# A change to a kernel

A Trainium2 kernel in raw Bass. Each change is traced through the code before it is run; then its result is given, and at the end why.

## The inputs

From the reference program:

~~~python
kernel_name = 'mk_metaformer_d1_conv_nchw256_f18715'
_drawn_inputs = setup_inputs
def setup_inputs(seed: int = 0):
    np.random.seed(seed)
    _w = jnp.asarray
    def _rec_inputs():
        import jax
        import jax.numpy as jnp
        _gk = jax.random.key(seed)
        x = -0.000929 + 1 * jax.random.normal(jax.random.fold_in(_gk, 1), (1, 256, 64, 64), jnp.float32)
        return x
    x = _rec_inputs()
    def _L0_conv_setup():
        import jax, jax.numpy as jnp
        import numpy as np
        N_FEAT = 256
        NUM_HEADS = 8
        EPS = 1e-12
        def _l2norm(t):
            n = jnp.linalg.norm(t, axis=-1, keepdims=True)
            return t / jnp.maximum(n, EPS)
        key = jax.random.key(seed)
        k1, k2, k3 = jax.random.split(key, 3)
        b, c, h, w = (1, N_FEAT, 64, 64)
        x = jax.random.normal(k1, (b, c, h, w), dtype=jnp.float32)
        w_qkv = jax.random.normal(k2, (3 * c, c), dtype=jnp.float32) * (1.0 / np.sqrt(c))
        w_proj = jax.random.normal(k3, (c, c), dtype=jnp.float32) * (1.0 / np.sqrt(c))
        temperature = jnp.ones((NUM_HEADS, 1, 1), dtype=jnp.float32)
        return {'x': x, 'w_qkv': w_qkv, 'w_proj': w_proj, 'temperature': temperature}
    _L0_conv_all = _L0_conv_setup()
    _L0_conv_in = {k: v for k, v in _L0_conv_all.items() if k in ('w_qkv', 'w_proj', 'temperature', )}
    del _L0_conv_all
    def _L0_ffn_setup():
        import jax, jax.numpy as jnp
        import numpy as np
        N_EXPERTS = 8
        TOP_K = 2
        key = jax.random.key(seed)
        ks = jax.random.split(key, 5)
        B, T, C, E, H = (8, 2048, 256, 8, 682)
        scale = 1.0 / np.sqrt(C)
        return {'x': jax.random.normal(ks[0], (B, T, C), dtype=jnp.float32), 'router_w': jax.random.normal(ks[1], (E, C), dtype=jnp.float32) * scale, 'w1': jax.random.normal(ks[2], (E, H, C), dtype=jnp.float32) * scale, 'w2': jax.random.normal(ks[3], (E, C, H), dtype=jnp.float32) * (1.0 / np.sqrt(H)), 'w3': jax.random.normal(ks[4], (E, H, C), dtype=jnp.float32) * scale}
    _L0_ffn_all = _L0_ffn_setup()
    _L0_ffn_in = {k: v for k, v in _L0_ffn_all.items() if k in ('router_w', 'w1', 'w2', 'w3', )}
    del _L0_ffn_all
    return {
        "x": x,
        "L0_conv_w_qkv": _L0_conv_in["w_qkv"],
        "L0_conv_w_proj": _L0_conv_in["w_proj"],
        "L0_conv_temperature": _L0_conv_in["temperature"],
        "L0_ffn_router_w": _L0_ffn_in["router_w"],
        "L0_ffn_w1": _L0_ffn_in["w1"],
        "L0_ffn_w2": _L0_ffn_in["w2"],
        "L0_ffn_w3": _L0_ffn_in["w3"],
    }
def setup_inputs(seed=0):
    import zlib
    import numpy as np
    out = dict(_drawn_inputs(seed))
    spreads = {'L0_conv_temperature': (1.0, 0.2)}
    factors = {}
    for name, (base, spread) in spreads.items():
        noise = np.random.default_rng([zlib.crc32(name.encode()), seed]).standard_normal(out[name].shape)
        drawn = base * np.exp(spread * noise) if base else spread * noise
        out[name] = jnp.asarray(drawn.astype(out[name].dtype))
    for name, factor in factors.items():
        out[name] = (out[name] * factor).astype(out[name].dtype)
    return out
~~~

## The kernel

This version passes the check below. Parts that the changes do not touch are left out, as marked.

~~~python
from contextlib import ExitStack
import concourse.bass as bass
from concourse import mybir
F32, F16, I32 = mybir.dt.float32, mybir.dt.float16, mybir.dt.int32
ACT = mybir.ActivationFunctionType
ALU = mybir.AluOpType
X = mybir.AxisListType.X
P = 128
C = 256
S = 4096
NH, D = 8, 32
CK = C // P
HALF = 4
W = 512
NW = S // W
NT = S // P
TW = W // P
E, H = 8, 682
HC = (H + P - 1) // P
HL = H - (HC - 1) * P
KR = 3 * D + 2
EPS_C, EPS_T, EPS_N = 1e-6, 1e-5, 1e-12
LO, HI = range(2)
R = S // C
RW = W // C
# ... lines 26 to 28 left out
def build(nc, x, wqkv, wproj, temp, rw, w1, w2, w3, out):
    x_v = x.rearrange("a (k p) h w -> p (a k) (h w)", p=P)
    out_v = out.rearrange("a (k p) h w -> p (a k) (h w)", p=P)
    with ExitStack() as ctx:
        def sb(name, shape, dt, c=ctx):
            return c.enter_context(nc.sbuf_tensor(name, shape, dt))
        def sem(name, c=ctx):
            return c.enter_context(nc.semaphore(name))
        ident = sb("ident", [P, P], F32)
        rwt = sb("rwt", [P, CK, E], F32)
        X1 = sb("X1", [P, NT, C], F32)
        ps = ctx.enter_context(nc.psum_tensor("ps", [P, 8, W], F32))
        with ExitStack() as ab:
            K8 = sb("K8", [P, NH, S], F16, ab)
            V = sb("V", [P, NT, C], F32, ab)
            Q8 = sb("Q8", [P, 2, HALF, W], F16, ab)
            QS = X1[:].rearrange("p t c -> p (t c)").bitcast(F16).rearrange("p (n a k w) -> p n a k w", n=NW, a=2, k=CK)
            wpt = sb("wpt", [P, CK, C], F32, ab)
            ones = sb("ones", [P, P], F32, ab)
            shh = sb("shh", [P, NH, 2], F16, ab)
            phase_a(nc, ab, sb, sem, ps, x_v, wqkv, wproj, temp, rw, ident, ones, rwt, wpt, K8, V, QS, shh, Q8, X1)
            phase_b(nc, sb, sem, ps, x_v, ident, ones, wpt, K8, V, QS, Q8, X1)
        phase_c(nc, sb, sem, ps, ident, rwt, X1, w1, w2, w3, out_v)
def phase_a(nc, ab, sb, sem, ps, x_v, wqkv, wproj, temp, rw, ident, ones, rwt, wpt, K8, V, QS, shh, Q8, X1):
    with ExitStack() as c:
# ... lines 54 to 65 left out
        x_in, w_in = sem("x_in", c), sem("w_in", c)
# ... lines 67 to 72 left out
        MEAN, VAR, QA, QB, NA, NB, VA, VB = range(8)
# ... lines 74 to 207 left out
def phase_b(nc, sb, sem, ps, x_v, ident, ones, wpt, K8, V, QS, Q8, X1):
    groups = group_plan()
    NG = len(groups)
    ACC, MISC = 6, 7
    with ExitStack() as c:
        NP = 3
# ... lines 214 to 218 left out
        O = sb("O", [P, TW, CK, HALF, D], F32, c)
        xres = sb("xres", [P, CK, W], F32, c)
        q_in, x_in = [sem(f"q_in{f}", c) for f in range(2)], sem("xr_in", c)
        scored, expd, pv_done = sem("scored", c), sem("expd", c), sem("pv_done", c)
        v_sum, g_sum, den_ps, den_rec, att_copied, att_ready, att_t = [sem(n, c) for n in ("v_sum", "g_sum", "den_ps", "den_rec", "att_copied", "att_ready", "att_t")]
        zeros, zeroed = sb("zeros", [P, W], F32, c), sem("zeroed", c)
# ... lines 225 to 241 left out
        VS = [len(steps(g)) for g in range(NG)]
        GS = [len(pool_steps(g)) for g in range(NG)]
        VH, GH = sum(VS), sum(GS)
        with nc.Block() as block:
            @block.sync
            def _(sp):
                def load_q(n, f):
                        for r, a in enumerate((1, 0, 1)):
                            for j in range(HALF):
                                sp.dma_start(Q8[r * D:(r + 1) * D, f, j, :],
                                             QS[j * D:(j + 1) * D, bass.ds(n, 1), a, f, :].rearrange("p b w -> p (b w)")).then_inc(q_in[f], 16)
                def load_x(at):
                    sp.dma_start(xres[:], x_v[:, :, bass.ds(at, W)]).then_inc(x_in, 16)
                load_q(0, 0)
                load_q(0, 1)
                load_x(0)
                with sp.Fori(0, NW - 1) as n:
                    chunk, at, added = sp.snap(n + 1), sp.snap((n + 1) * W), sp.snap(2 * n + 2)
                    read = [sp.snap(2 * NG * n + (f + 1) * NG) for f in range(2)]
                    for f in range(2):
                        sp.wait_ge(scored, read[f])
                        load_q(chunk, f)
                    sp.wait_ge(proj_ps, added)
                    load_x(at)
                sp.wait_ge(x_in, 16 * NW)
            def denominators(pe, n, f):
# ... lines 268 to 403 left out
def phase_c(nc, sb, sem, ps, ident, rwt, X1, w1, w2, w3, out_v):
    w1_v = w1.rearrange("(k p) e h -> p k e h", p=P)
    w3_v = w3.rearrange("(k p) e h -> p k e h", p=P)
    with ExitStack() as c:
        gates = sb("gates", [P, NT, E], F32, c)
        mean = sb("mean", [P, NT], F32, c)
        rs = sb("rs", [P, NT], F32, c)
        W1 = sb("W1", [P, CK, E, H], F32, c)
        W3 = sb("W3", [P, CK, E, H], F32, c)
        W2 = sb("W2", [P, E, HC, C], F32, c)
        w_in, wl = sem("w_inc", c), sem("wl", c)
        xt = sb("xt", [P, CK, P], F32, c)
        xhat = sb("xhat", [P, C], F32, c)
        route(nc, sb, sem, ps, ident, rwt, X1, gates, mean, rs, xt, xhat, W1, W2, W3, w1_v, w2, w3_v, w_in)
        sg = sb("sg", [P, H], F32, c)
        hh = sb("hh", [P, H], F32, c)
        hT = sb("hT", [P, HC, P], F32, c)
        fin = sb("fin", [P, C], F32, c)
        fo = sb("fo", [P, CK, P], F32, c)
        xn, t_ps, t_cp, h1_ps, h3_ps, sg_r, h_r, ht_ps, ht_cp, y_ps, fin_r, o_ps, o_cp, o_dma, yread, ones_ = [
            sem("c_" + n, c) for n in ("xn", "t_ps", "t_cp", "h1_ps", "h3_ps", "sg_r", "h_r", "ht_ps", "ht_cp", "y_ps", "fin_r", "o_ps", "o_cp", "o_dma", "yread", "ones")]
        A1, A3, AT, AY = 0, 2, 4, 6
        halves = [(0, W), (W, H)]
        rows = [P] * (HC - 1) + [HL]
        with nc.Block() as block:
            @block.vector
            def _(v):
                v.memset(fo[:, 0, 0:1], 0.0).then_inc(o_dma, 16)
                with v.Fori(0, NT) as t:
                    v.tensor_scalar(xhat[:], X1[:, bass.ds(t, 1), :].rearrange("p a c -> p (a c)"), mean[:, bass.ds(t, 1)], rs[:, bass.ds(t, 1)], ALU.subtract, ALU.mult).then_inc(xn, 1)
                    v.wait_ge(t_ps, t + 1)
                    v.tensor_copy(xt[:], ps[:, 7, 0:C].rearrange("p (k m) -> p k m", k=CK)).then_inc(t_cp, 1)
                    for e in range(E):
                        v.wait_ge(sg_r, E * t + e + 1)
                        v.wait_ge(h3_ps, E * t + e + 1)
                        for i, (a, b) in enumerate(halves):
                            m = v.scalar_tensor_tensor(hh[:, a:b], ps[:, A3 + i, 0:b - a], gates[:, bass.ds(t, 1), e], sg[:, a:b], ALU.mult, ALU.mult)
                            m.then_inc(h_r, 1)
                        v.wait_ge(ht_ps, E * t + e + 1)
                        v.tensor_copy(hT[:, 0:4], ps[:, AT].rearrange("p (k m) -> p k m", k=4)).then_inc(ht_cp, 1)
                        v.tensor_copy(hT[:, 4], ps[:, AT + 1, 0:P]).then_inc(ht_cp, 1)
                        v.tensor_copy(hT[0:HL, 5], ps[0:HL, AT + 1, P:2 * P]).then_inc(ht_cp, 1)
                    v.wait_ge(y_ps, t + 1)
                    v.tensor_tensor(fin[:], X1[:, bass.ds(t, 1), :].rearrange("p a c -> p (a c)"), ps[:, AY, 0:C], ALU.add).then_inc(fin_r, 1)
                    v.wait_ge(o_ps, t + 1)
                    v.wait_ge(o_dma, 16 * (t + 1))
                    v.tensor_copy(fo[:], ps[:, 7, C:2 * C].rearrange("p (k m) -> p k m", k=CK)).then_inc(o_cp, 1)
            @block.scalar
            def _(s):
                with s.Fori(0, NT) as t:
                    for e in range(E):
                        s.wait_ge(h1_ps, E * t + e + 1)
                        for i, (a, b) in enumerate(halves):
                            m = s.activation(sg[:, a:b], ps[:, A1 + i, 0:b - a], ACT.Silu)
                        m.then_inc(sg_r, 1)
                        s.wait_ge(h_r, 2 * (E * t + e + 1))
            @block.sync
            def _(sp):
                with sp.Fori(0, NT) as t:
                    at, ready = sp.snap(t * P), sp.snap(t + 1)
                    sp.wait_ge(o_cp, ready)
                    sp.dma_start(out_v[:, :, bass.ds(at, P)], fo[:]).then_inc(o_dma, 16)
                sp.wait_ge(o_dma, 16 * (NT + 1))
            @block.tensor
            def _(pe):
                with pe.Fori(0, NT) as t:
                    pe.wait_ge(xn, t + 1)
                    for k in range(CK):
                        m = pe.transpose(ps[:, 7, k * P:(k + 1) * P], xhat[:, k * P:(k + 1) * P], ident[:])
                    m.then_inc(t_ps, 1)
                    pe.wait_ge(t_cp, t + 1)
                    for e in range(E):
                        for bank, wt, s_ in ((A1, W1, h1_ps), (A3, W3, h3_ps)):
                            for i, (a, b) in enumerate(halves):
                                for k in range(CK):
                                    m = pe.matmul(ps[:, bank + i, 0:b - a], xt[:, k], wt[:, k, e, a:b], start=k == 0, stop=k == CK - 1)
                            m.then_inc(s_, 1)
                        pe.wait_ge(h_r, 2 * (E * t + e + 1))
                        for k in range(HC):
                            m = pe.transpose(ps[0:rows[k], AT + k // 4, (k % 4) * P:(k % 4 + 1) * P], hh[:, k * P:k * P + rows[k]], ident[:])
                        m.then_inc(ht_ps, 1)
                        pe.wait_ge(ht_cp, 3 * (E * t + e + 1))
                        for k in range(HC):
                            m = pe.matmul(ps[:, AY, 0:C], hT[0:rows[k], k], W2[0:rows[k], e, k, :], start=e == 0 and k == 0, stop=e == E - 1 and k == HC - 1)
                    m.then_inc(y_ps, 1)
                    pe.wait_ge(fin_r, t + 1)
                    for k in range(CK):
                        m = pe.transpose(ps[:, 7, C + k * P:C + (k + 1) * P], fin[:, k * P:(k + 1) * P], ident[:])
                    m.then_inc(o_ps, 1)
                    pe.wait_ge(o_cp, t + 1)
def route(nc, sb, sem, ps, ident, rwt, X1, gates, mean, rs, xt, xhat, W1, W2, W3, w1_v, w2, w3_v, w_in):
    with ExitStack() as c:
        st = sb("st", [P, NT, 6], F32, c)
        mv = sb("mv", [P, NT, 2], F32, c)
        lg = sb("lg", [P, NT, E], F32, c)
        pr = sb("pr", [P, NT, E], F32, c)
        m1 = sb("m1", [P, NT], F32, c)
        m2 = sb("m2", [P, NT], F32, c)
        mean2 = sb("mean2", [P, NT], F32, c)
        rev = sb("rev", [P, NT, E], F32, c)
        revi = sb("revi", [P, NT, E], I32, c)
        tmp = sb("tmp", [P, NT, E], F32, c)
        oh1 = sb("oh1", [P, NT, E], F32, c)
        oh2 = sb("oh2", [P, NT, E], F32, c)
        epst = sb("epst", [P, 1], F32, c)
        stat, var_r, std_r, xn, t_ps, t_cp, l_ps, l_cp, it, ex, mx, ch, eps_r = [sem("r_" + n, c) for n in (
            "stat", "var", "std", "xn", "t_ps", "t_cp", "l_ps", "l_cp", "it", "ex", "mx", "ch", "eps")]
        aggr = sem("r_aggr", c)
        B3 = [P, NT, E]
        with nc.Block() as block:
            @block.sync
            def _(sp):
                for e in range(E):
                    for k in range(CK):
                        sp.dma_start(W1[:, k, e, :], w1_v[:, k, e, :]).then_inc(w_in, 16)
                        sp.dma_start(W3[:, k, e, :], w3_v[:, k, e, :]).then_inc(w_in, 16)
                    sp.dma_start(W2[:, e, 0:HC - 1, :], w2[e, 0:(HC - 1) * P, :].rearrange("(k p) c -> p k c", p=P)).then_inc(w_in, 16)
                    sp.dma_start(W2[0:HL, e, HC - 1, :], w2[e, (HC - 1) * P:H, :]).then_inc(w_in, 16)
                sp.wait_ge(w_in, 16 * 6 * E)
            @block.gpsimd
            def _(g):
                g.iota(revi[:], pattern=[[0, NT], [-1, E]], base=E, channel_multiplier=0).then_inc(it, 1)
                g.memset(epst[:], EPS_T).then_inc(eps_r, 1)
            @block.vector
            def _(v):
                n_ch = [0]
                def chain(ins):
                    n_ch[0] += 1
                    ins.then_inc(ch, 1)
                    v.wait_ge(ch, n_ch[0])
# ... lines 534 to 539 left out
                v.tensor_copy(mean[:], mv[:, :, 0]).then_inc(var_r, 1)
                v.wait_ge(std_r, 1)
                chain(v.reciprocal(rs[:], rs[:]))
                with v.Fori(0, NT) as t:
                    v.tensor_scalar(xhat[:], X1[:, bass.ds(t, 1), :].rearrange("p a c -> p (a c)"), mean[:, bass.ds(t, 1)], rs[:, bass.ds(t, 1)], ALU.subtract, ALU.mult).then_inc(xn, 1)
                    v.wait_ge(t_ps, t + 1)
                    v.tensor_copy(xt[:], ps[:, 7, 0:C].rearrange("p (k m) -> p k m", k=CK)).then_inc(t_cp, 1)
                    v.wait_ge(l_ps, t + 1)
                    v.tensor_copy(lg[:, bass.ds(t, 1), :], ps[:, 6:7, 0:E]).then_inc(l_cp, 1)
                v.wait_ge(l_cp, NT)
                chain(v.tensor_reduce(m1[:], lg[:], X, ALU.max))
                chain(v.tensor_tensor(lg[:], lg[:], m1[:].rearrange("p (a b) -> p a b", b=1).broadcast_to(B3), ALU.subtract))
                v.memset(tmp[:, 0, 0:1], 0.0).then_inc(mx, 1)
                v.wait_ge(mx, 1)
                v.wait_ge(ex, 1)
                chain(v.tensor_reduce(m1[:], pr[:], X, ALU.add))
                chain(v.reciprocal(m1[:], m1[:]))
                chain(v.tensor_tensor(pr[:], pr[:], m1[:].rearrange("p (a b) -> p a b", b=1).broadcast_to(B3), ALU.mult))
                v.wait_ge(it, 1)
                chain(v.tensor_copy(rev[:], revi[:]))
                def pick(best, oh, probs):
                    chain(v.tensor_reduce(best[:], probs[:], X, ALU.max))
                    b = best[:].rearrange("p (a b) -> p a b", b=1).broadcast_to(B3)
                    chain(v.tensor_tensor(oh[:], probs[:], b, ALU.is_equal))
                    chain(v.tensor_tensor(oh[:], oh[:], rev[:], ALU.mult))
                    chain(v.tensor_reduce(mean2[:], oh[:], X, ALU.max))
                    chain(v.tensor_tensor(oh[:], rev[:], mean2[:].rearrange("p (a b) -> p a b", b=1).broadcast_to(B3), ALU.is_equal))
                pick(m1, oh1, pr)
                chain(v.tensor_scalar(tmp[:], oh1[:], -1.0, 1.0, ALU.mult, ALU.add))
                chain(v.tensor_tensor(tmp[:], tmp[:], pr[:], ALU.mult))
                chain(v.tensor_tensor(tmp[:], tmp[:], oh1[:], ALU.subtract))
                pick(m2, oh2, tmp)
                chain(v.tensor_tensor(mean2[:], m1[:], m2[:], ALU.add))
                chain(v.tensor_scalar(mean2[:], mean2[:], 1e-9, None, ALU.add))
                chain(v.reciprocal(mean2[:], mean2[:]))
                chain(v.tensor_tensor(oh1[:], oh1[:], oh2[:], ALU.add))
                chain(v.tensor_tensor(gates[:], oh1[:], pr[:], ALU.mult))
                chain(v.tensor_tensor(gates[:], gates[:], mean2[:].rearrange("p (a b) -> p a b", b=1).broadcast_to(B3), ALU.mult))
            @block.scalar
            def _(s):
                s.wait_ge(eps_r, 1)
                s.wait_ge(var_r, 1)
                s.activation(rs[:], mv[:, :, 1], ACT.Sqrt, bias=epst[:]).then_inc(std_r, 1)
                s.wait_ge(mx, 1)
                s.activation(pr[:], lg[:], ACT.Exp).then_inc(ex, 1)
            @block.tensor
            def _(pe):
                with pe.Fori(0, NT) as t:
                    pe.wait_ge(xn, t + 1)
                    for k in range(CK):
                        m = pe.transpose(ps[:, 7, k * P:(k + 1) * P], xhat[:, k * P:(k + 1) * P], ident[:])
                    m.then_inc(t_ps, 1)
                    pe.wait_ge(t_cp, t + 1)
                    for k in range(CK):
                        m = pe.matmul(ps[:, 6, 0:E], xt[:, k], rwt[:, k], start=k == 0, stop=k == CK - 1)
                    m.then_inc(l_ps, 1)
                    pe.wait_ge(l_cp, t + 1)
def kernel(**inputs):
# ... lines 598 to 612 left out
    for name, a in laid.items():
        a = np.ascontiguousarray(a)
        arrays[f"in_{name}"] = a
        args.append(nc.dram_tensor(f"in_{name}", a.shape, mybir.dt.from_np(a.dtype), kind="ExternalInput").ap())
    args.append(nc.dram_tensor("result", (1, C, 64, 64), F32, kind="ExternalOutput").ap())
# ... lines 618 to 621 left out
~~~

## The check

Each version is built for the chip and then run in the instruction-level simulator with its race detector on. The run must end, and the outputs must be finite and agree with the reference within bounds. A version can fail by a data race, a semaphore race, a deadlock, NaN or inf, wrong values, a read of memory that it has not written, or a refusal by the build. The simulator fills memory that was never written with NaN and refuses most reads of bytes that still belong to an earlier tile. The race detector takes semaphore waits and drains, with what follows from them, as order. Queue order serves between TensorE's matmuls and transposes, except in the row-tile case below; on another engine it does not order a compute instruction's write after an earlier compute instruction's read, whatever the distance. It also counts as data races, when nothing orders them, two engines on one PSUM bank and 32-partition quadrant, reads included; two matmuls from different row tiles of one tiling mode into one bank and quadrant; and two Pool instructions in which different Q7 cores both read or both write the same 16 partitions, the cores being counted from each operand's start partition. A wait on an engine's compute instruction covers its earlier compute instructions. Most reads of SBUF or PSUM bytes last written under another tensor's name are refused, padding included.

## Change 1, to the kernel above

~~~diff
--- before.py
+++ after.py
@@ -19,6 +19,8 @@
 HC = (H + P - 1) // P
 HL = H - (HC - 1) * P
 KR = 3 * D + 2
+NTS = (2 * S + E * (P - 1)) // P
+NS = (NTS + 1) * P
 EPS_C, EPS_T, EPS_N = 1e-6, 1e-5, 1e-12
 LO, HI = range(2)
 R = S // C
@@ -29,6 +31,8 @@
 def build(nc, x, wqkv, wproj, temp, rw, w1, w2, w3, out):
     x_v = x.rearrange("a (k p) h w -> p (a k) (h w)", p=P)
     out_v = out.rearrange("a (k p) h w -> p (a k) (h w)", p=P)
+    sorted_x = nc.dram_tensor("sorted_x", (NS, C), F32, kind="Internal").ap()
+    sorted_y = nc.dram_tensor("sorted_y", (NTS * P, C), F32, kind="Internal").ap()
     with ExitStack() as ctx:
         def sb(name, shape, dt, c=ctx):
             return c.enter_context(nc.sbuf_tensor(name, shape, dt))
@@ -47,8 +51,8 @@
             ones = sb("ones", [P, P], F32, ab)
             shh = sb("shh", [P, NH, 2], F16, ab)
             phase_a(nc, ab, sb, sem, ps, x_v, wqkv, wproj, temp, rw, ident, ones, rwt, wpt, K8, V, QS, shh, Q8, X1)
-            phase_b(nc, sb, sem, ps, x_v, ident, ones, wpt, K8, V, QS, Q8, X1)
-        phase_c(nc, sb, sem, ps, ident, rwt, X1, w1, w2, w3, out_v)
+            phase_b(nc, sb, sem, ps, x_v, ident, ones, wpt, K8, V, QS, Q8, X1, sorted_x)
+        phase_c(nc, sb, sem, ps, ident, rwt, X1, w1, w2, w3, sorted_x, sorted_y, out_v)
 def phase_a(nc, ab, sb, sem, ps, x_v, wqkv, wproj, temp, rw, ident, ones, rwt, wpt, K8, V, QS, shh, Q8, X1):
     with ExitStack() as c:
         work = sb("work", [P, 16, W], F32, c)
@@ -205,7 +209,7 @@
                         m.then_inc(v_ps, 1)
                     pe.wait_ge(v_ready, TW * (n + 1))
                     pe.wait_ge(n_std, 4 * (n + 1))
-def phase_b(nc, sb, sem, ps, x_v, ident, ones, wpt, K8, V, QS, Q8, X1):
+def phase_b(nc, sb, sem, ps, x_v, ident, ones, wpt, K8, V, QS, Q8, X1, sorted_x):
     groups = group_plan()
     NG = len(groups)
     ACC, MISC = 6, 7
@@ -221,7 +225,7 @@
         q_in, x_in = [sem(f"q_in{f}", c) for f in range(2)], sem("xr_in", c)
         scored, expd, pv_done = sem("scored", c), sem("expd", c), sem("pv_done", c)
         v_sum, g_sum, den_ps, den_rec, att_copied, att_ready, att_t = [sem(n, c) for n in ("v_sum", "g_sum", "den_ps", "den_rec", "att_copied", "att_ready", "att_t")]
-        zeros, zeroed = sb("zeros", [P, W], F32, c), sem("zeroed", c)
+        zeros, zeroed, cleared = sb("zeros", [P, W], F32, c), sem("zeroed", c), sem("cleared", c)
         proj_ps, x1_ready = sem("proj_ps", c), sem("x1_ready", c)
         def pool_takes(t, j):
             return j == HALF - 1
@@ -255,6 +259,9 @@
                 load_q(0, 0)
                 load_q(0, 1)
                 load_x(0)
+                sp.wait_ge(zeroed, 1)
+                for i in range(NTS + 1):
+                    sp.dma_start(sorted_x[i * P:(i + 1) * P, :], zeros[:, 0:C]).then_inc(cleared, 16)
                 with sp.Fori(0, NW - 1) as n:
                     chunk, at, added = sp.snap(n + 1), sp.snap((n + 1) * W), sp.snap(2 * n + 2)
                     read = [sp.snap(2 * NG * n + (f + 1) * NG) for f in range(2)]
@@ -264,6 +271,7 @@
                     sp.wait_ge(proj_ps, added)
                     load_x(at)
                 sp.wait_ge(x_in, 16 * NW)
+                sp.wait_ge(cleared, 16 * (NTS + 1))
             def denominators(pe, n, f):
                 pe.wait_ge(v_sum, (2 * n + f + 1) * VH)
                 pe.wait_ge(g_sum, (2 * n + f + 1) * GH)
@@ -401,129 +409,73 @@
                             else:
                                 g_.wait_ge(g_sum, base + k)
                                 g_.tensor_tensor(psums[:, 0], psums[:, 0], src, ALU.add).then_inc(g_sum, 1)
-def phase_c(nc, sb, sem, ps, ident, rwt, X1, w1, w2, w3, out_v):
-    w1_v = w1.rearrange("(k p) e h -> p k e h", p=P)
-    w3_v = w3.rearrange("(k p) e h -> p k e h", p=P)
+def phase_c(nc, sb, sem, ps, ident, rwt, X1, w1, w2, w3, sorted_x, sorted_y, out_v):
     with ExitStack() as c:
-        gates = sb("gates", [P, NT, E], F32, c)
-        mean = sb("mean", [P, NT], F32, c)
-        rs = sb("rs", [P, NT], F32, c)
-        W1 = sb("W1", [P, CK, E, H], F32, c)
-        W3 = sb("W3", [P, CK, E, H], F32, c)
+        gate = sb("gate", [P, 2, NT], F32, c)
+        slot = sb("slot", [P, 2, NT], I32, c)
+        expert = sb("expert", [1, NTS], I32, c)
+        W1 = sb("W1", [P, E, CK, H], F32, c)
+        W3 = sb("W3", [P, E, CK, H], F32, c)
         W2 = sb("W2", [P, E, HC, C], F32, c)
-        w_in, wl = sem("w_inc", c), sem("wl", c)
-        xt = sb("xt", [P, CK, P], F32, c)
-        xhat = sb("xhat", [P, C], F32, c)
-        route(nc, sb, sem, ps, ident, rwt, X1, gates, mean, rs, xt, xhat, W1, W2, W3, w1_v, w2, w3_v, w_in)
-        sg = sb("sg", [P, H], F32, c)
-        hh = sb("hh", [P, H], F32, c)
-        hT = sb("hT", [P, HC, P], F32, c)
-        fin = sb("fin", [P, C], F32, c)
-        fo = sb("fo", [P, CK, P], F32, c)
-        xn, t_ps, t_cp, h1_ps, h3_ps, sg_r, h_r, ht_ps, ht_cp, y_ps, fin_r, o_ps, o_cp, o_dma, yread, ones_ = [
-            sem("c_" + n, c) for n in ("xn", "t_ps", "t_cp", "h1_ps", "h3_ps", "sg_r", "h_r", "ht_ps", "ht_cp", "y_ps", "fin_r", "o_ps", "o_cp", "o_dma", "yread", "ones")]
-        A1, A3, AT, AY = 0, 2, 4, 6
-        halves = [(0, W), (W, H)]
-        rows = [P] * (HC - 1) + [HL]
-        with nc.Block() as block:
-            @block.vector
-            def _(v):
-                v.memset(fo[:, 0, 0:1], 0.0).then_inc(o_dma, 16)
-                with v.Fori(0, NT) as t:
-                    v.tensor_scalar(xhat[:], X1[:, bass.ds(t, 1), :].rearrange("p a c -> p (a c)"), mean[:, bass.ds(t, 1)], rs[:, bass.ds(t, 1)], ALU.subtract, ALU.mult).then_inc(xn, 1)
-                    v.wait_ge(t_ps, t + 1)
-                    v.tensor_copy(xt[:], ps[:, 7, 0:C].rearrange("p (k m) -> p k m", k=CK)).then_inc(t_cp, 1)
-                    for e in range(E):
-                        v.wait_ge(sg_r, E * t + e + 1)
-                        v.wait_ge(h3_ps, E * t + e + 1)
-                        for i, (a, b) in enumerate(halves):
-                            m = v.scalar_tensor_tensor(hh[:, a:b], ps[:, A3 + i, 0:b - a], gates[:, bass.ds(t, 1), e], sg[:, a:b], ALU.mult, ALU.mult)
-                            m.then_inc(h_r, 1)
-                        v.wait_ge(ht_ps, E * t + e + 1)
-                        v.tensor_copy(hT[:, 0:4], ps[:, AT].rearrange("p (k m) -> p k m", k=4)).then_inc(ht_cp, 1)
-                        v.tensor_copy(hT[:, 4], ps[:, AT + 1, 0:P]).then_inc(ht_cp, 1)
-                        v.tensor_copy(hT[0:HL, 5], ps[0:HL, AT + 1, P:2 * P]).then_inc(ht_cp, 1)
-                    v.wait_ge(y_ps, t + 1)
-                    v.tensor_tensor(fin[:], X1[:, bass.ds(t, 1), :].rearrange("p a c -> p (a c)"), ps[:, AY, 0:C], ALU.add).then_inc(fin_r, 1)
-                    v.wait_ge(o_ps, t + 1)
-                    v.wait_ge(o_dma, 16 * (t + 1))
-                    v.tensor_copy(fo[:], ps[:, 7, C:2 * C].rearrange("p (k m) -> p k m", k=CK)).then_inc(o_cp, 1)
-            @block.scalar
-            def _(s):
-                with s.Fori(0, NT) as t:
-                    for e in range(E):
-                        s.wait_ge(h1_ps, E * t + e + 1)
-                        for i, (a, b) in enumerate(halves):
-                            m = s.activation(sg[:, a:b], ps[:, A1 + i, 0:b - a], ACT.Silu)
-                        m.then_inc(sg_r, 1)
-                        s.wait_ge(h_r, 2 * (E * t + e + 1))
-            @block.sync
-            def _(sp):
-                with sp.Fori(0, NT) as t:
-                    at, ready = sp.snap(t * P), sp.snap(t + 1)
-                    sp.wait_ge(o_cp, ready)
-                    sp.dma_start(out_v[:, :, bass.ds(at, P)], fo[:]).then_inc(o_dma, 16)
-                sp.wait_ge(o_dma, 16 * (NT + 1))
-            @block.tensor
-            def _(pe):
-                with pe.Fori(0, NT) as t:
-                    pe.wait_ge(xn, t + 1)
-                    for k in range(CK):
-                        m = pe.transpose(ps[:, 7, k * P:(k + 1) * P], xhat[:, k * P:(k + 1) * P], ident[:])
-                    m.then_inc(t_ps, 1)
-                    pe.wait_ge(t_cp, t + 1)
-                    for e in range(E):
-                        for bank, wt, s_ in ((A1, W1, h1_ps), (A3, W3, h3_ps)):
-                            for i, (a, b) in enumerate(halves):
-                                for k in range(CK):
-                                    m = pe.matmul(ps[:, bank + i, 0:b - a], xt[:, k], wt[:, k, e, a:b], start=k == 0, stop=k == CK - 1)
-                            m.then_inc(s_, 1)
-                        pe.wait_ge(h_r, 2 * (E * t + e + 1))
-                        for k in range(HC):
-                            m = pe.transpose(ps[0:rows[k], AT + k // 4, (k % 4) * P:(k % 4 + 1) * P], hh[:, k * P:k * P + rows[k]], ident[:])
-                        m.then_inc(ht_ps, 1)
-                        pe.wait_ge(ht_cp, 3 * (E * t + e + 1))
-                        for k in range(HC):
-                            m = pe.matmul(ps[:, AY, 0:C], hT[0:rows[k], k], W2[0:rows[k], e, k, :], start=e == 0 and k == 0, stop=e == E - 1 and k == HC - 1)
-                    m.then_inc(y_ps, 1)
-                    pe.wait_ge(fin_r, t + 1)
-                    for k in range(CK):
-                        m = pe.transpose(ps[:, 7, C + k * P:C + (k + 1) * P], fin[:, k * P:(k + 1) * P], ident[:])
-                    m.then_inc(o_ps, 1)
-                    pe.wait_ge(o_cp, t + 1)
-def route(nc, sb, sem, ps, ident, rwt, X1, gates, mean, rs, xt, xhat, W1, W2, W3, w1_v, w2, w3_v, w_in):
+        route(nc, sb, sem, ps, ident, rwt, X1, gate, slot, expert, W1, W2, W3, w1, w2, w3, sorted_x)
+        experts(nc, sb, sem, ps, ident, expert, W1, W2, W3, sorted_x, sorted_y)
+        combine(nc, sb, sem, ps, ident, X1, gate, slot, sorted_y, out_v)
+def route(nc, sb, sem, ps, ident, rwt, X1, gate, slot, expert, W1, W2, W3, w1, w2, w3, sorted_x):
     with ExitStack() as c:
+        XH = sb("XH", [P, NT, C], F32, c)
         st = sb("st", [P, NT, 6], F32, c)
         mv = sb("mv", [P, NT, 2], F32, c)
+        rs = sb("rs", [P, NT, 1], F32, c)
+        xt = sb("xt", [P, CK, P], F32, c)
         lg = sb("lg", [P, NT, E], F32, c)
         pr = sb("pr", [P, NT, E], F32, c)
-        m1 = sb("m1", [P, NT], F32, c)
-        m2 = sb("m2", [P, NT], F32, c)
-        mean2 = sb("mean2", [P, NT], F32, c)
-        rev = sb("rev", [P, NT, E], F32, c)
-        revi = sb("revi", [P, NT, E], I32, c)
-        tmp = sb("tmp", [P, NT, E], F32, c)
-        oh1 = sb("oh1", [P, NT, E], F32, c)
-        oh2 = sb("oh2", [P, NT, E], F32, c)
+        best = sb("best", [P, NT, 1], F32, c)
+        best2 = sb("best2", [P, NT, 1], F32, c)
+        top = sb("top", [P, NT, 1], F32, c)
+        rev = sb("rev", [P, E], F32, c)
+        revi = sb("revi", [P, E], I32, c)
+        tile_no = sb("tile_no", [1, NTS], F32, c)
+        ended = sb("ended", [1, NTS], F32, c)
+        tile_noi = sb("tile_noi", [1, NTS], I32, c)
+        tmp = lg
+        oh = [sb(f"oh{i}", [P, NT, E], F32, c) for i in range(2)]
+        cnt = [pr, tmp]
+        before = sb("before", [P, P], F32, c)
+        ones = sb("ones_c", [P, P], F32, c)
+        tiles_f = sb("tiles_f", [P, 3, E], F32, c)
+        tiles_i = sb("tiles_i", [P, E], I32, c)
         epst = sb("epst", [P, 1], F32, c)
-        stat, var_r, std_r, xn, t_ps, t_cp, l_ps, l_cp, it, ex, mx, ch, eps_r = [sem("r_" + n, c) for n in (
-            "stat", "var", "std", "xn", "t_ps", "t_cp", "l_ps", "l_cp", "it", "ex", "mx", "ch", "eps")]
-        aggr = sem("r_aggr", c)
+        w_in, cst, stat, aggr, var_r, std_r, xn, t_ps, t_cp, l_ps, l_cp, ex, mx, ch, masks, ranks, slots, sent = [sem("r_" + n, c) for n in (
+            "w_in", "cst", "stat", "aggr", "var", "std", "xn", "t_ps", "t_cp", "l_ps", "l_cp", "ex", "mx", "ch", "masks", "ranks", "slots", "sent")]
         B3 = [P, NT, E]
+        TP, LG, RK, TOT = 7, 6, 5, 4
+        w1_v = w1.rearrange("(k p) e h -> p e k h", p=P)
+        w3_v = w3.rearrange("(k p) e h -> p e k h", p=P)
         with nc.Block() as block:
             @block.sync
             def _(sp):
                 for e in range(E):
-                    for k in range(CK):
-                        sp.dma_start(W1[:, k, e, :], w1_v[:, k, e, :]).then_inc(w_in, 16)
-                        sp.dma_start(W3[:, k, e, :], w3_v[:, k, e, :]).then_inc(w_in, 16)
+                    sp.dma_start(W1[:, e], w1_v[:, e]).then_inc(w_in, 16)
+                    sp.dma_start(W3[:, e], w3_v[:, e]).then_inc(w_in, 16)
                     sp.dma_start(W2[:, e, 0:HC - 1, :], w2[e, 0:(HC - 1) * P, :].rearrange("(k p) c -> p k c", p=P)).then_inc(w_in, 16)
                     sp.dma_start(W2[0:HL, e, HC - 1, :], w2[e, (HC - 1) * P:H, :]).then_inc(w_in, 16)
-                sp.wait_ge(w_in, 16 * 6 * E)
+                sp.wait_ge(w_in, 16 * 4 * E)
             @block.gpsimd
             def _(g):
-                g.iota(revi[:], pattern=[[0, NT], [-1, E]], base=E, channel_multiplier=0).then_inc(it, 1)
-                g.memset(epst[:], EPS_T).then_inc(eps_r, 1)
+                g.iota(revi[:], pattern=[[-1, E]], base=E, channel_multiplier=0).then_inc(cst, 1)
+                g.memset(epst[:], EPS_T).then_inc(cst, 1)
+                g.memset(ones[:], 1.0).then_inc(cst, 1)
+                g.memset(before[:], 0.0).then_inc(cst, 1)
+                g.wait_ge(cst, 4)
+                g.affine_select(out=before[:], in_=before[:], compare_op=ALU.is_ge, fill=1.0, base=0,
+                                pattern=[[-1, P]], channel_multiplier=1).then_inc(cst, 1)
+                g.wait_ge(cst, 5)
+                g.iota(tile_noi[:], pattern=[[1, NTS]], base=0, channel_multiplier=0).then_inc(cst, 1)
+                g.wait_ge(slots, 1)
+                for t in range(NT):
+                    for i in range(2):
+                        g.indirect_dma_start(sorted_x[:, :], bass.IndirectOffsetOnAxis(slot[:, i, t:t + 1], 0), XH[:, t, :], None).then_inc(sent, 16)
+                g.wait_ge(sent, 16 * 2 * NT)
             @block.vector
             def _(v):
                 n_ch = [0]
@@ -537,63 +489,277 @@
                     v.wait_ge(stat, t + 1)
                     v.bn_aggr(mv[:, t, :], st[:, t]).then_inc(aggr, 1)
                 v.wait_ge(aggr, NT)
-                v.tensor_copy(mean[:], mv[:, :, 0]).then_inc(var_r, 1)
+                v.tensor_copy(best[:, :, 0], mv[:, :, 0]).then_inc(var_r, 1)
                 v.wait_ge(std_r, 1)
                 chain(v.reciprocal(rs[:], rs[:]))
+                v.wait_ge(var_r, 1)
+                for t in range(NT):
+                    v.tensor_scalar(XH[:, t], X1[:, t], best[:, t], rs[:, t], ALU.subtract, ALU.mult).then_inc(xn, 1)
                 with v.Fori(0, NT) as t:
-                    v.tensor_scalar(xhat[:], X1[:, bass.ds(t, 1), :].rearrange("p a c -> p (a c)"), mean[:, bass.ds(t, 1)], rs[:, bass.ds(t, 1)], ALU.subtract, ALU.mult).then_inc(xn, 1)
                     v.wait_ge(t_ps, t + 1)
-                    v.tensor_copy(xt[:], ps[:, 7, 0:C].rearrange("p (k m) -> p k m", k=CK)).then_inc(t_cp, 1)
+                    v.tensor_copy(xt[:], ps[:, TP, 0:C].rearrange("p (k m) -> p k m", k=CK)).then_inc(t_cp, 1)
                     v.wait_ge(l_ps, t + 1)
-                    v.tensor_copy(lg[:, bass.ds(t, 1), :], ps[:, 6:7, 0:E]).then_inc(l_cp, 1)
+                    v.tensor_copy(lg[:, bass.ds(t, 1), :], ps[:, LG:LG + 1, 0:E]).then_inc(l_cp, 1)
                 v.wait_ge(l_cp, NT)
-                chain(v.tensor_reduce(m1[:], lg[:], X, ALU.max))
-                chain(v.tensor_tensor(lg[:], lg[:], m1[:].rearrange("p (a b) -> p a b", b=1).broadcast_to(B3), ALU.subtract))
-                v.memset(tmp[:, 0, 0:1], 0.0).then_inc(mx, 1)
-                v.wait_ge(mx, 1)
+                chain(v.tensor_reduce(best[:, :, 0], lg[:], X, ALU.max))
+                v.tensor_tensor(lg[:], lg[:], best[:].broadcast_to(B3), ALU.subtract).then_inc(mx, 1)
                 v.wait_ge(ex, 1)
-                chain(v.tensor_reduce(m1[:], pr[:], X, ALU.add))
-                chain(v.reciprocal(m1[:], m1[:]))
-                chain(v.tensor_tensor(pr[:], pr[:], m1[:].rearrange("p (a b) -> p a b", b=1).broadcast_to(B3), ALU.mult))
-                v.wait_ge(it, 1)
+                chain(v.tensor_reduce(best[:, :, 0], pr[:], X, ALU.add))
+                chain(v.reciprocal(best[:], best[:]))
+                chain(v.tensor_tensor(pr[:], pr[:], best[:].broadcast_to(B3), ALU.mult))
+                v.wait_ge(cst, 6)
                 chain(v.tensor_copy(rev[:], revi[:]))
-                def pick(best, oh, probs):
-                    chain(v.tensor_reduce(best[:], probs[:], X, ALU.max))
-                    b = best[:].rearrange("p (a b) -> p a b", b=1).broadcast_to(B3)
-                    chain(v.tensor_tensor(oh[:], probs[:], b, ALU.is_equal))
-                    chain(v.tensor_tensor(oh[:], oh[:], rev[:], ALU.mult))
-                    chain(v.tensor_reduce(mean2[:], oh[:], X, ALU.max))
-                    chain(v.tensor_tensor(oh[:], rev[:], mean2[:].rearrange("p (a b) -> p a b", b=1).broadcast_to(B3), ALU.is_equal))
-                pick(m1, oh1, pr)
-                chain(v.tensor_scalar(tmp[:], oh1[:], -1.0, 1.0, ALU.mult, ALU.add))
+                rev_b = rev[:].rearrange("p (a e) -> p a e", a=1).broadcast_to(B3)
+                def pick(val, mask, probs):
+                    chain(v.tensor_reduce(val[:, :, 0], probs[:], X, ALU.max))
+                    chain(v.tensor_tensor(mask[:], probs[:], val[:].broadcast_to(B3), ALU.is_equal))
+                    chain(v.tensor_tensor(mask[:], mask[:], rev_b, ALU.mult))
+                    chain(v.tensor_reduce(top[:, :, 0], mask[:], X, ALU.max))
+                    chain(v.tensor_tensor(mask[:], mask[:], top[:].broadcast_to(B3), ALU.is_equal))
+                pick(best, oh[0], pr)
+                chain(v.tensor_scalar(tmp[:], oh[0][:], -1.0, 1.0, ALU.mult, ALU.add))
                 chain(v.tensor_tensor(tmp[:], tmp[:], pr[:], ALU.mult))
-                chain(v.tensor_tensor(tmp[:], tmp[:], oh1[:], ALU.subtract))
-                pick(m2, oh2, tmp)
-                chain(v.tensor_tensor(mean2[:], m1[:], m2[:], ALU.add))
-                chain(v.tensor_scalar(mean2[:], mean2[:], 1e-9, None, ALU.add))
-                chain(v.reciprocal(mean2[:], mean2[:]))
-                chain(v.tensor_tensor(oh1[:], oh1[:], oh2[:], ALU.add))
-                chain(v.tensor_tensor(gates[:], oh1[:], pr[:], ALU.mult))
-                chain(v.tensor_tensor(gates[:], gates[:], mean2[:].rearrange("p (a b) -> p a b", b=1).broadcast_to(B3), ALU.mult))
+                chain(v.tensor_tensor(tmp[:], tmp[:], oh[0][:], ALU.subtract))
+                pick(best2, oh[1], tmp)
+                v.tensor_tensor(tmp[:], oh[0][:], oh[1][:], ALU.add).then_inc(masks, 1)
+                chain(v.tensor_tensor(top[:], best[:], best2[:], ALU.add))
+                chain(v.tensor_scalar(top[:], top[:], 1e-9, None, ALU.add))
+                chain(v.reciprocal(top[:], top[:]))
+                v.tensor_tensor(gate[:, 0], best[:, :, 0], top[:, :, 0], ALU.mult).then_inc(aggr, 1)
+                v.tensor_tensor(gate[:, 1], best2[:, :, 0], top[:, :, 0], ALU.mult).then_inc(aggr, 1)
+                v.wait_ge(ranks, 1)
+                tot = ps[:, TOT, 0:NT * E].rearrange("p (t e) -> p t e", t=NT)
+                chain(v.tensor_copy(cnt[0][:], tot))
+                cur, d = 0, 1
+                while d < NT:
+                    a, b = cnt[cur], cnt[1 - cur]
+                    chain(v.tensor_copy(b[:, 0:d], a[:, 0:d]))
+                    chain(v.tensor_tensor(b[:, d:NT], a[:, d:NT], a[:, 0:NT - d], ALU.add))
+                    cur, d = 1 - cur, 2 * d
+                total = cnt[cur]
+                chain(v.tensor_scalar(tiles_f[:, 0], total[:, NT - 1], float(P - 1), None, ALU.add))
+                chain(v.tensor_copy(tiles_i[:], tiles_f[:, 0]))
+                chain(v.tensor_scalar(tiles_i[:], tiles_i[:], P.bit_length() - 1, None, ALU.logical_shift_right))
+                chain(v.tensor_copy(tiles_f[:, 0], tiles_i[:]))
+                src, d = 0, 1
+                while d < E:
+                    chain(v.tensor_copy(tiles_f[:, 1 - src, 0:d], tiles_f[:, src, 0:d]))
+                    chain(v.tensor_tensor(tiles_f[:, 1 - src, d:E], tiles_f[:, src, d:E], tiles_f[:, src, 0:E - d], ALU.add))
+                    src, d = 1 - src, 2 * d
+                ends, base = tiles_f[:, src], tiles_f[:, 1 - src]
+                chain(v.tensor_copy(tile_no[:], tile_noi[:]))
+                chain(v.memset(ended[:], 0.0))
+                for e in range(E):
+                    chain(v.scalar_tensor_tensor(ended[:], tile_no[:], ends[0:1, e:e + 1], ended[:], ALU.is_ge, ALU.add))
+                v.tensor_scalar(expert[:], ended[:], float(E - 1), None, ALU.min).then_inc(aggr, 1)
+                chain(v.tensor_copy(tiles_f[:, 2], tiles_i[:]))
+                chain(v.tensor_tensor(base, ends, tiles_f[:, 2], ALU.subtract))
+                chain(v.tensor_scalar(base, base, float(P), None, ALU.mult))
+                other = cnt[1 - cur]
+                chain(v.tensor_tensor(other[:], total[:], tot, ALU.subtract))
+                chain(v.tensor_tensor(other[:], other[:], ps[:, RK, 0:NT * E].rearrange("p (t e) -> p t e", t=NT), ALU.add))
+                chain(v.tensor_tensor(other[:], other[:], base.rearrange("p (a e) -> p a e", a=1).broadcast_to(B3), ALU.add))
+                for i in range(2):
+                    chain(v.tensor_tensor(oh[i][:], oh[i][:], other[:], ALU.mult))
+                    chain(v.tensor_reduce(best[:, :, 0], oh[i][:], X, ALU.add))
+                    m = v.tensor_copy(slot[:, i], best[:, :, 0])
+                    if i == 0:
+                        chain(m)
+                    else:
+                        m.then_inc(slots, 1)
             @block.scalar
             def _(s):
-                s.wait_ge(eps_r, 1)
-                s.wait_ge(var_r, 1)
-                s.activation(rs[:], mv[:, :, 1], ACT.Sqrt, bias=epst[:]).then_inc(std_r, 1)
+                s.wait_ge(cst, 2)
+                s.wait_ge(aggr, NT)
+                s.activation(rs[:, :, 0], mv[:, :, 1], ACT.Sqrt, bias=epst[:]).then_inc(std_r, 1)
                 s.wait_ge(mx, 1)
                 s.activation(pr[:], lg[:], ACT.Exp).then_inc(ex, 1)
             @block.tensor
             def _(pe):
-                with pe.Fori(0, NT) as t:
+                for t in range(NT):
                     pe.wait_ge(xn, t + 1)
+                    if t:
+                        pe.wait_ge(l_cp, t)
                     for k in range(CK):
-                        m = pe.transpose(ps[:, 7, k * P:(k + 1) * P], xhat[:, k * P:(k + 1) * P], ident[:])
+                        m = pe.transpose(ps[:, TP, k * P:(k + 1) * P], XH[:, t, k * P:(k + 1) * P], ident[:])
                     m.then_inc(t_ps, 1)
                     pe.wait_ge(t_cp, t + 1)
                     for k in range(CK):
-                        m = pe.matmul(ps[:, 6, 0:E], xt[:, k], rwt[:, k], start=k == 0, stop=k == CK - 1)
+                        m = pe.matmul(ps[:, LG, 0:E], xt[:, k], rwt[:, k], start=k == 0, stop=k == CK - 1)
                     m.then_inc(l_ps, 1)
-                    pe.wait_ge(l_cp, t + 1)
+                pe.wait_ge(masks, 1)
+                pe.wait_ge(cst, 5)
+                both = tmp[:].rearrange("p t e -> p (t e)")
+                pe.matmul(ps[:, RK, 0:NT * E], before[:], both, start=True, stop=True)
+                pe.matmul(ps[:, TOT, 0:NT * E], ones[:], both, start=True, stop=True).then_inc(ranks, 1)
+def experts(nc, sb, sem, ps, ident, expert, W1, W2, W3, sorted_x, sorted_y):
+    with ExitStack() as c:
+        xs = sb("xs", [P, C], F32, c)
+        xt = sb("xt2", [P, CK, P], F32, c)
+        sg = sb("sg", [P, H], F32, c)
+        hh = sb("hh", [P, H], F32, c)
+        hT = sb("hT", [P, HC, P], F32, c)
+        y = sb("y", [P, C], F32, c)
+        x_in, t_ps, t_cp, h1_ps, h3_ps, sg_r, h_r, ht_ps, ht_cp, ht_cs, y_ps, y_cp, y_out = [sem("e_" + n, c) for n in (
+            "x_in", "t_ps", "t_cp", "h1_ps", "h3_ps", "sg_r", "h_r", "ht_ps", "ht_cp", "ht_cs", "y_ps", "y_cp", "y_out")]
+        A1, A3, AT, AY, AX = 0, 2, 4, 6, 7
+        halves = [(0, W), (W, H)]
+        rows = [P] * (HC - 1) + [HL]
+        with nc.Block() as block:
+            @block.sync
+            def _(sp):
+                sp.dma_start(xs[:], sorted_x[0:P, :]).then_inc(x_in, 16)
+                with sp.Fori(0, NTS) as i:
+                    following, turned, copied, at = sp.snap((i + 1) * P), sp.snap(i + 1), sp.snap(i + 1), sp.snap(i * P)
+                    sp.wait_ge(t_ps, turned)
+                    sp.dma_start(xs[:], sorted_x[bass.ds(following, P), :]).then_inc(x_in, 16)
+                    sp.wait_ge(y_cp, copied)
+                    sp.dma_start(sorted_y[bass.ds(at, P), :], y[:]).then_inc(y_out, 16)
+                sp.wait_ge(y_out, 16 * NTS)
+                sp.wait_ge(x_in, 16 * (NTS + 1))
+            @block.tensor
+            def _(pe):
+                def turn_x(i):
+                    pe.wait_ge(x_in, 16 * (i + 1))
+                    for k in range(CK):
+                        m = pe.transpose(ps[:, AX, k * P:(k + 1) * P], xs[:, k * P:(k + 1) * P], ident[:])
+                    m.then_inc(t_ps, 1)
+                def expand(w, bank, e, done):
+                    for n, (a, b) in enumerate(halves):
+                        for k in range(CK):
+                            m = pe.matmul(ps[:, bank + n, 0:b - a], xt[:, k], w[:, bass.ds(e, 1), k, a:b].rearrange("p a h -> p (a h)"), start=k == 0, stop=k == CK - 1)
+                    m.then_inc(done, 1)
+                def turn_h(i):
+                    pe.wait_ge(h_r, 2 * (i + 1))
+                    for k in range(HC):
+                        m = pe.transpose(ps[0:rows[k], AT + k // 4, (k % 4) * P:(k % 4 + 1) * P], hh[:, k * P:k * P + rows[k]], ident[:])
+                    m.then_inc(ht_ps, 1)
+                def shrink(i, e):
+                    pe.wait_ge(ht_cp, 2 * (i + 1))
+                    pe.wait_ge(ht_cs, i + 1)
+                    for k in range(HC):
+                        m = pe.matmul(ps[:, AY, 0:C], hT[0:rows[k], k], W2[0:rows[k], bass.ds(e, 1), k, :].rearrange("p a c -> p (a c)"), start=k == 0, stop=k == HC - 1)
+                    m.then_inc(y_ps, 1)
+                def load_expert(i):
+                    return pe.value_load(expert[0:1, bass.ds(i, 1)], min_val=0, max_val=E - 1)
+                turn_x(0)
+                pe.wait_ge(t_cp, 1)
+                e0 = load_expert(0)
+                expand(W1, A1, e0, h1_ps)
+                expand(W3, A3, e0, h3_ps)
+                turn_x(1)
+                with pe.Fori(1, NTS) as i:
+                    e = load_expert(i)
+                    pe.wait_ge(t_cp, i + 1)
+                    pe.wait_ge(sg_r, i)
+                    expand(W1, A1, e, h1_ps)
+                    turn_h(i - 1)
+                    expand(W3, A3, e, h3_ps)
+                    turn_x(i + 1)
+                    shrink(i - 1, load_expert(i - 1))
+                turn_h(NTS - 1)
+                shrink(NTS - 1, load_expert(NTS - 1))
+            @block.scalar
+            def _(s):
+                def silu(i):
+                    s.wait_ge(h1_ps, i + 1)
+                    for n, (a, b) in enumerate(halves):
+                        m = s.activation(sg[:, a:b], ps[:, A1 + n, 0:b - a], ACT.Silu)
+                    m.then_inc(sg_r, 1)
+                def turned(i):
+                    s.wait_ge(ht_ps, i + 1)
+                    s.activation(hT[:, 0:4], ps[:, AT].rearrange("p (k m) -> p k m", k=4), ACT.Copy).then_inc(ht_cs, 1)
+                silu(0)
+                with s.Fori(1, NTS) as i:
+                    s.wait_ge(h_r, 2 * i)
+                    silu(i)
+                    turned(i - 1)
+                turned(NTS - 1)
+            @block.vector
+            def _(v):
+                def x_copy(i):
+                    v.wait_ge(t_ps, i + 1)
+                    v.tensor_copy(xt[:], ps[:, AX, 0:C].rearrange("p (k m) -> p k m", k=CK)).then_inc(t_cp, 1)
+                def gated(i):
+                    v.wait_ge(sg_r, i + 1)
+                    v.wait_ge(h3_ps, i + 1)
+                    for n, (a, b) in enumerate(halves):
+                        v.tensor_tensor(hh[:, a:b], sg[:, a:b], ps[:, A3 + n, 0:b - a], ALU.mult).then_inc(h_r, 1)
+                def turned(i):
+                    v.wait_ge(ht_ps, i + 1)
+                    v.tensor_copy(hT[:, 4], ps[:, AT + 1, 0:P]).then_inc(ht_cp, 1)
+                    v.tensor_copy(hT[0:HL, 5], ps[0:HL, AT + 1, P:2 * P]).then_inc(ht_cp, 1)
+                def y_copy(i, first=False):
+                    v.wait_ge(y_ps, i + 1)
+                    if not first:
+                        v.wait_ge(y_out, 16 * i)
+                    v.tensor_copy(y[:], ps[:, AY, 0:C]).then_inc(y_cp, 1)
+                x_copy(0)
+                gated(0)
+                v.wait_ge(h3_ps, 1)
+                x_copy(1)
+                v.wait_ge(ht_ps, 1)
+                turned(0)
+                v.wait_ge(h3_ps, 2)
+                gated(1)
+                x_copy(2)
+                y_copy(0, first=True)
+                with v.Fori(2, NTS) as i:
+                    turned(i - 1)
+                    gated(i)
+                    x_copy(i + 1)
+                    y_copy(i - 1)
+                turned(NTS - 1)
+                y_copy(NTS - 1)
+def combine(nc, sb, sem, ps, ident, X1, gate, slot, sorted_y, out_v):
+    NB = 4
+    with ExitStack() as c:
+        Y = sb("Y", [P, NB, 2, C], F32, c)
+        fin = sb("fin", [P, 2, C], F32, c)
+        fo = sb("fo", [P, 2, CK, P], F32, c)
+        y_in = [sem(f"y_in{b}", c) for b in range(NB)]
+        part, fin_r, o_ps, o_cp = [sem("f_" + n, c) for n in ("part", "fin_r", "o_ps", "o_cp")]
+        o_out = [sem(f"o_out{b}", c) for b in range(2)]
+        with nc.Block() as block:
+            @block.gpsimd
+            def _(g):
+                for t in range(NT):
+                    if t >= NB:
+                        g.wait_ge(fin_r, t - NB + 1)
+                    for i in range(2):
+                        g.indirect_dma_start(Y[:, t % NB, i, :], None, sorted_y[:, :], bass.IndirectOffsetOnAxis(slot[:, i, t:t + 1], 0)).then_inc(y_in[t % NB], 16)
+            @block.vector
+            def _(v):
+                for t in range(NT):
+                    v.wait_ge(y_in[t % NB], 32 * (t // NB + 1))
+                    if t >= 2:
+                        v.wait_ge(o_ps, t - 1)
+                    v.scalar_tensor_tensor(fin[:, t % 2], Y[:, t % NB, 0], gate[:, 0, t:t + 1], X1[:, t], ALU.mult, ALU.add).then_inc(part, 1)
+                    v.wait_ge(part, t + 1)
+                    v.scalar_tensor_tensor(fin[:, t % 2], Y[:, t % NB, 1], gate[:, 1, t:t + 1], fin[:, t % 2], ALU.mult, ALU.add).then_inc(fin_r, 1)
+            @block.tensor
+            def _(pe):
+                for t in range(NT):
+                    pe.wait_ge(fin_r, t + 1)
+                    if t >= 2:
+                        pe.wait_ge(o_cp, t - 1)
+                    for k in range(CK):
+                        m = pe.transpose(ps[:, t % 2, k * P:(k + 1) * P], fin[:, t % 2, k * P:(k + 1) * P], ident[:])
+                    m.then_inc(o_ps, 1)
+            @block.scalar
+            def _(s):
+                for t in range(NT):
+                    s.wait_ge(o_ps, t + 1)
+                    if t >= 2:
+                        s.wait_ge(o_out[t % 2], 16 * (t // 2))
+                    s.activation(fo[:, t % 2], ps[:, t % 2, 0:C].rearrange("p (k m) -> p k m", k=CK), ACT.Copy).then_inc(o_cp, 1)
+            @block.sync
+            def _(sp):
+                for t in range(NT):
+                    sp.wait_ge(o_cp, t + 1)
+                    sp.dma_start(out_v[:, :, t * P:(t + 1) * P], fo[:, t % 2]).then_inc(o_out[t % 2], 16)
+                for b in range(2):
+                    sp.wait_ge(o_out[b], 16 * (NT // 2))
 def kernel(**inputs):
     import numpy as np
     import concourse.bacc as bacc
~~~

### Trace

1. Hunks in order.
   - Constants NTS and NS are added: (8192 + 8·127)//128 = 71, and NS = 72·128.
   - `build` makes DRAM tensors `sorted_x` (72 tiles) and `sorted_y` (71 tiles).
   - `phase_b` gets a semaphore `cleared` and 72 zero-fill DMAs on sync.
   - `phase_c` becomes `route`, `experts` and `combine`, with `gate`, `slot`, `expert` and reordered W1/W3.
   - `route` now normalises all tokens into `XH`, counts in PSUM banks 4 and 5, and scatters on Pool.
   - `experts` loops over 71 sorted tiles, using banks 0 to 7.
   - `combine` gathers two rows per token, using banks 0 and 1.

2. Zero fill. Does every row of `sorted_x` get a writer? `for i in range(NTS + 1)` writes 72 tiles of 128 rows, from `zeros[:, 0:C]` after `sp.wait_ge(zeroed, 1)`. The producer of `zeroed` is in left-out lines. The end, `sp.wait_ge(cleared, 16 * (NTS + 1))`, asks for 1152, the full sum of 72 increments, so the fill has landed before the block ends.

3. Space in `route`, in bytes per partition.
   - Persistent: X1 32768, W1 and W3 43648 each, W2 49152, ident 512, rwt 64, gate 256, slot 256, expert 284. The sum is 170588.
   - XH adds 32768, giving 203356.
   - The rest: st 768, mv 256, rs 128, xt 1024, lg and pr 2048, best/best2/top 384, rev and revi 64, three rows of 284 = 852, oh 2048, before and ones 1024, tiles_f 96, tiles_i 32, epst 4. That is 8728.
   - The total is 212084 against about 212,800. By SBUF — State Buffer of the Trainium skill, about 208 KiB is usable. It fits by roughly 700 bytes before padding, which on the odd-sized rows is small.

4. Ranks. `affine_select` keeps 0 where p − j ≥ 0 and fills 1 elsewhere, so before[k, m] = 1 for k < m, and the matmul counts earlier tokens of the tile. The token scan runs d = 1, 2, 4, 8, 16, five swaps, so `total` is cnt[1], which is tmp. PE read tmp before `ranks`, and Vector waits `ranks` first. `total − tot` is the exclusive prefix. With E = 8 the expert scan swaps three times, so ends is row 1 and base row 0, later ends minus tiles. Slots are distinct and below 71·128 = 9088.

5. Is `best` overwritten while still read? XH's `tensor_scalar` reads it. The next write follows `v.wait_ge(l_cp, NT)`, incremented by later Vector copies, which covers the reads. The second reduction into `best` follows `ex`, which follows `mx` on the subtract that read it. The `gate` products are followed by `chain` waits before the slot loop writes `best`.

6. PSUM in `route`. PE for t ≥ 1 waits `l_cp` ≥ t, so banks 6 and 7 have been read before the transposes rewrite bank 7 and the matmuls bank 6. Each VectorE instruction has at most one PSUM tensor input: `other` adds SBUF to bank 5 and subtracts bank 4 separately. Legal.

7. Scatter. Sixty-four indirect DMAs write disjoint rows of `sorted_x` without mutual waits, which is safe by address if the slots are distinct (step 4). `g.wait_ge(sent, 16 * 2 * NT)` asks for 1024, the full count. How the detector bounds an indirect target is not shown.

8. `experts`, SP queue, by hand. Before the loop: load tile 0, `x_in` = 16.
   - i = 0: wait `t_ps` ≥ 1, load tile 1 (`x_in` to 32), then `sp.wait_ge(y_cp, copied)` with copied = 1, then store y.
   - i = 1: wait `t_ps` ≥ 2, load tile 2 (`x_in` to 48), wait `y_cp` ≥ 2.
   
   So the load of tile 2 stands behind `y_cp` ≥ 1 on the same in-order stream. Does anything reach `y_cp` = 1 without tile 2?

9. PE queue. `turn_x(0)` needs 16: met. `t_cp` ≥ 1 comes from Vector's `x_copy(0)`. The two expands of tile 0 run. `turn_x(1)` needs 32: met by SP's i = 0, and `t_ps` becomes 2. Loop i = 1:
   - `t_cp` ≥ 2 and `sg_r` ≥ 1;
   - `expand(W1, …)`;
   - `turn_h(0)` with `h_r` ≥ 2;
   - `expand(W3, …)`;
   - `turn_x(i + 1)`, that is `turn_x(2)`, which waits `x_in` ≥ 48;
   - only then `shrink(i - 1, …)`, that is `shrink(0)`, the first increment of `y_ps`.

10. Are the earlier waits of step 9 met? Vector runs `x_copy(0)` (`t_cp` 1), then `gated(0)` after `sg_r` 1 and `h3_ps` 1 (`h_r` 2), then `x_copy(1)` (`t_cp` 2). ScalarE runs `silu(0)`, then in its loop waits `h_r` ≥ 2, runs `silu(1)` after `h1_ps` 2, then `turned(0)` after `ht_ps` 1. Vector's `turned(0)` likewise needs `ht_ps` 1. So PE does arrive at `turn_x(2)`.

11. Closing the loop. `y_cp` is incremented only by `v.tensor_copy(y[:], ps[:, AY, 0:C]).then_inc(y_cp, 1)` in `y_copy`. `y_copy(0, first=True)` waits `y_ps` ≥ 1, from `shrink(0)`. `shrink(0)` is behind `turn_x(2)` on PE, and `turn_x(2)` needs `x_in` 48. That load is SP's second iteration, behind `y_cp` ≥ 1. Vector also stands at `x_copy(2)`, which needs `t_ps` ≥ 3 from the same `turn_x(2)`, ahead of its `y_copy(0)`. No other instruction increments `x_in`, `y_ps` or `y_cp`. SP, PE and Vector wait in a ring, whatever the timing.

12. Does the count of `x_in` let PE pass another way? At SP's stopping point two loads of 16 have been issued: 32. The wait asks for 48. It cannot.

13. Remaining places, briefly. `expert` is read by `value_load` in a later block; its writer is followed by chain waits. Its values are clamped to 7. `hT[0:HL, 5]` is written on 42 rows and read on 42. In `combine`, `y_in[b]` asks 32 per use with one pair in flight per buffer, and `o_out` is split by parity. Both come after the stop anyway.

14. Weighing. The ring of step 11 is certain on every schedule, in the first trips of `experts`. What could precede it is a refusal over the narrow space of step 3 or a detector complaint on the scatter of step 7, both only possible. The forecast is a deadlock: SP waiting for `y_cp`, PE for `x_in`, Vector for `t_ps`.

Verdict before the run: it deadlocks (chance of passing: 3 in 100).

### Result

The version deadlocked.

~~~text
DeadlockException: Deadlock detected!
simulate(): machine quiescent with 14 timeline(s) still parked — deadlock:
  Core 0: DVE waits for PE, PE waits for SP, SP waits for DVE.
  The program has branches, so an instruction said to be still to come may never run.
  Core 0: DVE is stuck at I-4868 (TensorCopy, kernel.py:682): e_t_ps (Sem161) is 2 and must be >= 3. PE I-4701 (Matmult, kernel.py:625) would add 1, but comes 1 instruction after I-4700, where PE is stuck.
  Core 0: PE is stuck at I-4700 (Matmult, kernel.py:625): e_x_in (Sem160) is 32 and must be >= 48. SP I-4553 (DMACopy, kernel.py:615) adds 16 on each pass of its loop, and SP is stuck in th
~~~

## Trying a fix

Step 11 of the trace found this ring, and steps 8 to 10 supply its counts. DVE's `e_t_ps` 2 of 3 is `x_copy(2)`, PE's `e_x_in` 32 of 48 is `turn_x(2)`. The message is cut inside PE's entry, where it comes to SP, whose stop is its `y_cp` wait. Issuing each load one store earlier breaks the ring.

~~~diff
--- before.py
+++ after.py
@@ -610,10 +610,14 @@
             def _(sp):
                 sp.dma_start(xs[:], sorted_x[0:P, :]).then_inc(x_in, 16)
-                with sp.Fori(0, NTS) as i:
-                    following, turned, copied, at = sp.snap((i + 1) * P), sp.snap(i + 1), sp.snap(i + 1), sp.snap(i * P)
+                sp.wait_ge(t_ps, 1)
+                sp.dma_start(xs[:], sorted_x[P:2 * P, :]).then_inc(x_in, 16)
+                with sp.Fori(0, NTS - 1) as i:
+                    following, turned, copied, at = sp.snap((i + 2) * P), sp.snap(i + 2), sp.snap(i + 1), sp.snap(i * P)
                     sp.wait_ge(t_ps, turned)
                     sp.dma_start(xs[:], sorted_x[bass.ds(following, P), :]).then_inc(x_in, 16)
                     sp.wait_ge(y_cp, copied)
                     sp.dma_start(sorted_y[bass.ds(at, P), :], y[:]).then_inc(y_out, 16)
+                sp.wait_ge(y_cp, NTS)
+                sp.dma_start(sorted_y[(NTS - 1) * P:NTS * P, :], y[:]).then_inc(y_out, 16)
                 sp.wait_ge(y_out, 16 * NTS)
                 sp.wait_ge(x_in, 16 * (NTS + 1))
~~~

The load of tile 2 now waits only for `t_ps` 2, which `turn_x(1)` gives, and stands ahead of the `y_cp` 1 wait. In general tile i + 2 stands behind the store of tile i − 1, whose `shrink` precedes `turn_x(i + 2)`. Counts hold: 72 loads, the last at row 71·128 inside `sorted_x`, and 71 stores. No buffer is added. The remaining risk is a fault in the later trips or in `combine`, which the deadlock hid. Chance of passing: 83 in 100.

The patched version passed the check.

The run confirms that the ring is gone and that later trips, the last store and `combine` pass with it; the patched version was not run on a chip. The patch cures the fault by reordering the SP queue. One `xs` and one `y` still serve, so every part of the change stays. Each store i but the last now also stands behind `t_ps` ≥ i + 2, but PE runs `turn_x(i + 1)` before `shrink(i, ...)` anyway, so that wait closes no new ring.

## Why change 1 failed

The deciding rule comes from the code: each engine meets its waits in the order written. Before the change no load could stand behind a store here, because the token loop read `X1` and the weights from SBUF, and its sync queue carried output stores alone.

A chip would hang too, since no increment could come from elsewhere; the Trainium skill's Debugging Trainium Hangs page lists an unsatisfiable set of semaphore waits as a usual cause. A chip was not run.

The trace in hindsight. Steps 8 to 12 decided it.

Step 11 overstates once: "No other instruction increments `x_in`, `y_ps` or `y_cp`". The pre-loop load of tile 0 also increments `x_in`, and the final `shrink` and other `y_copy` calls increment the other two. The first is already inside the 32 and the rest lie behind the stop, so the ring stands.

The total of 212084 bytes in step 3 recounts correctly; the run shows that the build found room. The doubt of step 7 over the scatter is settled for the simulator by the patched version, which leaves those lines alone. Step 2 rested on left-out lines for `zeroed`.

To carry over. When a consumer loop is software-pipelined, write out the first trips of every queue: a load that the pipeline needs ahead of a result must not sit on a queue behind a wait for that result.
